# Reordering of ScalarE, VectorE and GpSimd work in the pipelined loop: previous-token products, first layernorm statistics, and the time-mix residual moved to the next trip

A Trainium2 kernel in raw Bass, reviewed for correctness before it was run.

## The reference

~~~python
import numpy as np
import jax
import jax.numpy as jnp
def _softmax(x, axis=-1):
    return jax.nn.softmax(x, axis=axis)
def _gelu(x):
    return jax.nn.gelu(x, approximate=True)
def _silu(x):
    return jax.nn.silu(x)
def _sigmoid(x):
    return jax.nn.sigmoid(x)
def _layernorm(x, axis=-1, eps=1e-05):
    m = jnp.mean(x, axis=axis, keepdims=True)
    v = jnp.var(x, axis=axis, keepdims=True)
    return (x - m) / jnp.sqrt(v + eps)
def _scatter_add(tgt, idx, src, axis=0):
    return tgt.at[idx].add(src)
def _segment_sum(src, seg, n):
    return jax.ops.segment_sum(src, seg, n)
kernel_name = 'mk_vit_tower_postln_d1_tok_img1024_r4_1daa1b'
def setup_inputs(seed: int=0):
    np.random.seed(seed)
    _w = jnp.asarray
    def _rec_inputs():
        import jax
        import jax.numpy as jnp
        _rk = jax.random.key(seed)
        x = -0.00150118 + 0.499729 * jax.random.normal(jax.random.fold_in(_rk, 1), (32, 256, 64, 2), jnp.float32)
        return x
    x = _rec_inputs()
    def _L0_tok_setup():
        import jax, jax.numpy as jnp
        import numpy as np
        import math
        H = 256
        N = 64
        CH = 1
        SEQ_L = 256
        key = jax.random.key(seed)
        k1, k2, k3, k4 = jax.random.split(key, 4)
        log_dt = jax.random.uniform(k1, (H,), dtype=jnp.float32, minval=math.log(0.001), maxval=math.log(0.1))
        inv_A_real = jnp.log(0.5 * jnp.ones((H, N), jnp.float32)) + 0.1 * jax.random.normal(k2, (H, N), dtype=jnp.float32)
        A_imag = jnp.broadcast_to(math.pi * jnp.arange(N, dtype=jnp.float32), (H, N)).copy()
        B_ri = jax.random.normal(k3, (H, N, 2), dtype=jnp.float32) * 0.5
        C_ri = jax.random.normal(k4, (CH, H, N, 2), dtype=jnp.float32) * 0.5
        return {'log_dt': log_dt, 'inv_A_real': inv_A_real, 'A_imag': A_imag, 'B_ri': B_ri, 'C_ri': C_ri, 'L': SEQ_L}
    _L0_tok_all = _L0_tok_setup()
    _L0_tok_in = {k: v for k, v in _L0_tok_all.items() if k in ('log_dt', 'inv_A_real', 'A_imag', 'B_ri')}
    del _L0_tok_all
    def _L0_attn_setup():
        import jax, jax.numpy as jnp
        import numpy as np
        LN_EPS = 1e-05
        WKV_EPS = 1e-08
        NEG_INF = -1e+38
        def _layernorm(x, g, b):
            m = jnp.mean(x, axis=-1, keepdims=True)
            v = jnp.mean(jnp.square(x - m), axis=-1, keepdims=True)
            return (x - m) * jax.lax.rsqrt(v + LN_EPS) * g + b
        def _wkv(w, u, k, v):
            B, T, C = k.shape
            aa0 = jnp.zeros((B, C), k.dtype)
            bb0 = jnp.full((B, C), NEG_INF, k.dtype)
            def step(carry, kv_t):
                aa, bb = carry
                kk, vv = kv_t
                ww = u + kk
                p = jnp.maximum(bb, ww)
                e1 = jnp.exp(bb - p)
                e2 = jnp.exp(ww - p)
                y_t = (e1 * aa + e2 * vv) / (e1 + e2 + WKV_EPS)
                ww = w + bb
                p = jnp.maximum(ww, kk)
                e1 = jnp.exp(ww - p)
                e2 = jnp.exp(kk - p)
                aa = e1 * aa + e2 * vv
                bb = p + jnp.log(e1 + e2 + WKV_EPS)
                return ((aa, bb), y_t)
            (aa, bb), ys = jax.lax.scan(step, (aa0, bb0), (jnp.swapaxes(k, 0, 1), jnp.swapaxes(v, 0, 1)))
            y = jnp.swapaxes(ys, 0, 1)
            new_state = jnp.stack([aa, bb], axis=-1)
            return (y, new_state)
        def _reference_tuple_inner(x, time_decay, time_first, W_tm, g1, b1, tmk, tmv, tmr, W_cm, W_cp, g2, b2, cmk, cmr):
            x_prev = jnp.concatenate([x[:, :1], x[:, :-1]], axis=1)
            kvr = _layernorm(x, g1, b1) @ W_tm
            k, v, r = jnp.split(kvr, 3, axis=-1)
            k = k * tmk + x_prev * (1.0 - tmk)
            v = v * tmv + x_prev * (1.0 - tmv)
            r = jax.nn.sigmoid(r * tmr + x_prev * (1.0 - tmr))
            y, new_state = _wkv(time_decay, time_first, k, v)
            x = x + r * y
            xp = jnp.concatenate([x[:, -1:], x[:, :-1]], axis=1)
            xn = _layernorm(x, g2, b2)
            kk = xn @ W_cm
            cmk4 = jnp.tile(cmk, (1, 1, 4))
            xp4 = jnp.tile(xp, (1, 1, 4))
            kk = kk * cmk4 + xp4 * (1.0 - cmk4)
            rr = jax.nn.sigmoid(xn * cmr + xp * (1.0 - cmr))
            vv = jnp.square(jax.nn.relu(kk)) @ W_cp
            x = x + rr * vv
            return (x, new_state)
        key = jax.random.key(seed)
        ks = jax.random.split(key, 12)
        B, T, C = (8, 512, 256)
        scale = 0.02
        return {'x': jax.random.normal(ks[0], (B, T, C), jnp.float32), 'time_decay': jax.random.uniform(ks[1], (C,), jnp.float32, -1.0, 1.0), 'time_first': jax.random.uniform(ks[2], (C,), jnp.float32, -1.0, 1.0), 'W_tm': jax.random.normal(ks[3], (C, 3 * C), jnp.float32) * scale, 'g1': jnp.ones((C,), jnp.float32), 'b1': jnp.zeros((C,), jnp.float32), 'tmk': jax.random.uniform(ks[4], (1, 1, C), jnp.float32), 'tmv': jax.random.uniform(ks[5], (1, 1, C), jnp.float32), 'tmr': jax.random.uniform(ks[6], (1, 1, C), jnp.float32), 'W_cm': jax.random.normal(ks[7], (C, 4 * C), jnp.float32) * scale, 'W_cp': jax.random.normal(ks[8], (4 * C, C), jnp.float32) * scale, 'g2': jnp.ones((C,), jnp.float32), 'b2': jnp.zeros((C,), jnp.float32), 'cmk': jax.random.uniform(ks[9], (1, 1, C), jnp.float32), 'cmr': jax.random.uniform(ks[10], (1, 1, C), jnp.float32)}
    _L0_attn_all = _L0_attn_setup()
    _L0_attn_in = {k: v for k, v in _L0_attn_all.items() if k in ('time_decay', 'time_first', 'W_tm', 'g1', 'b1', 'tmk', 'tmv', 'tmr', 'W_cm', 'W_cp', 'g2', 'b2', 'cmk', 'cmr')}
    del _L0_attn_all
    def _L0_ffn_setup():
        import jax, jax.numpy as jnp
        import numpy as np
        D_IN, D_HID = (256, 1024)
        def _ternary(key, shape):
            return jax.random.randint(key, shape, -1, 2).astype(jnp.float32)
        def _tlin(x, w, s):
            return jnp.einsum('bsi,oi->bso', x, w) * s
        key = jax.random.key(seed)
        ks = jax.random.split(key, 12)
        inv = lambda fan: 1.0 / np.sqrt(fan).astype(np.float32)
        return {'x': jax.random.normal(ks[0], (4, 512, D_IN), dtype=jnp.float32), 'w1_w': _ternary(ks[1], (D_HID, D_IN)), 'w1_s': jax.random.uniform(ks[2], (D_HID,), dtype=jnp.float32) * inv(D_IN), 'w2_w': _ternary(ks[3], (D_HID, D_IN)), 'w2_s': jax.random.uniform(ks[4], (D_HID,), dtype=jnp.float32) * inv(D_IN), 'h1_w': _ternary(ks[5], (D_HID, D_HID)), 'h1_s': jax.random.uniform(ks[6], (D_HID,), dtype=jnp.float32) * inv(D_HID), 'h2_w': _ternary(ks[7], (D_HID, D_HID)), 'h2_s': jax.random.uniform(ks[8], (D_HID,), dtype=jnp.float32) * inv(D_HID), 'w3_w': _ternary(ks[9], (D_IN, D_HID)), 'w3_s': jax.random.uniform(ks[10], (D_IN,), dtype=jnp.float32) * inv(D_HID)}
    _L0_ffn_all = _L0_ffn_setup()
    _L0_ffn_in = {k: v for k, v in _L0_ffn_all.items() if k in ('w1_w', 'w1_s', 'w2_w', 'w2_s', 'h1_w', 'h1_s', 'h2_w', 'h2_s', 'w3_w', 'w3_s')}
    del _L0_ffn_all
    return {'x': x, 'L0_tok_log_dt': _L0_tok_in['log_dt'], 'L0_tok_inv_A_real': _L0_tok_in['inv_A_real'], 'L0_tok_A_imag': _L0_tok_in['A_imag'], 'L0_tok_B_ri': _L0_tok_in['B_ri'], 'L0_attn_time_decay': _L0_attn_in['time_decay'], 'L0_attn_time_first': _L0_attn_in['time_first'], 'L0_attn_W_tm': _L0_attn_in['W_tm'], 'L0_attn_g1': _L0_attn_in['g1'], 'L0_attn_b1': _L0_attn_in['b1'], 'L0_attn_tmk': _L0_attn_in['tmk'], 'L0_attn_tmv': _L0_attn_in['tmv'], 'L0_attn_tmr': _L0_attn_in['tmr'], 'L0_attn_W_cm': _L0_attn_in['W_cm'], 'L0_attn_W_cp': _L0_attn_in['W_cp'], 'L0_attn_g2': _L0_attn_in['g2'], 'L0_attn_b2': _L0_attn_in['b2'], 'L0_attn_cmk': _L0_attn_in['cmk'], 'L0_attn_cmr': _L0_attn_in['cmr'], 'L0_ffn_w1_w': _L0_ffn_in['w1_w'], 'L0_ffn_w1_s': _L0_ffn_in['w1_s'], 'L0_ffn_w2_w': _L0_ffn_in['w2_w'], 'L0_ffn_w2_s': _L0_ffn_in['w2_s'], 'L0_ffn_h1_w': _L0_ffn_in['h1_w'], 'L0_ffn_h1_s': _L0_ffn_in['h1_s'], 'L0_ffn_h2_w': _L0_ffn_in['h2_w'], 'L0_ffn_h2_s': _L0_ffn_in['h2_s'], 'L0_ffn_w3_w': _L0_ffn_in['w3_w'], 'L0_ffn_w3_s': _L0_ffn_in['w3_s']}
def reference(x, L0_tok_log_dt, L0_tok_inv_A_real, L0_tok_A_imag, L0_tok_B_ri, L0_attn_time_decay, L0_attn_time_first, L0_attn_W_tm, L0_attn_g1, L0_attn_b1, L0_attn_tmk, L0_attn_tmv, L0_attn_tmr, L0_attn_W_cm, L0_attn_W_cp, L0_attn_g2, L0_attn_b2, L0_attn_cmk, L0_attn_cmr, L0_ffn_w1_w, L0_ffn_w1_s, L0_ffn_w2_w, L0_ffn_w2_s, L0_ffn_h1_w, L0_ffn_h1_s, L0_ffn_h2_w, L0_ffn_h2_s, L0_ffn_w3_w, L0_ffn_w3_s):
    import jax
    import jax.numpy as jnp
    def _L0_tok_ref(log_dt, inv_A_real, A_imag, B_ri, C_ri, L):
        import jax, jax.numpy as jnp
        import numpy as np
        import math
        H = 256
        N = 64
        CH = 1
        SEQ_L = 256
        dt = jnp.exp(log_dt)
        A = -jnp.exp(inv_A_real) + 1j * A_imag
        B = B_ri[..., 0] + 1j * B_ri[..., 1]
        C = C_ri[..., 0] + 1j * C_ri[..., 1]
        dtA = A * dt[:, None]
        dA = (1.0 + dtA / 2) / (1.0 - dtA / 2)
        C_term = C * B[None]
        log_dA = jnp.log(dA)
        V = jnp.exp(log_dA[:, :, None] * jnp.arange(L))
        K = 2.0 * jnp.einsum('chn,hnl->chl', C_term, V).real
        return K.astype(jnp.float32)
    def _L0_attn_ref(x, time_decay, time_first, W_tm, g1, b1, tmk, tmv, tmr, W_cm, W_cp, g2, b2, cmk, cmr):
        import jax, jax.numpy as jnp
        import numpy as np
        LN_EPS = 1e-05
        WKV_EPS = 1e-08
        NEG_INF = -1e+38
        def _layernorm(x, g, b):
            m = jnp.mean(x, axis=-1, keepdims=True)
            v = jnp.mean(jnp.square(x - m), axis=-1, keepdims=True)
            return (x - m) * jax.lax.rsqrt(v + LN_EPS) * g + b
        def _wkv(w, u, k, v):
            B, T, C = k.shape
            aa0 = jnp.zeros((B, C), k.dtype)
            bb0 = jnp.full((B, C), NEG_INF, k.dtype)
            def step(carry, kv_t):
                aa, bb = carry
                kk, vv = kv_t
                ww = u + kk
                p = jnp.maximum(bb, ww)
                e1 = jnp.exp(bb - p)
                e2 = jnp.exp(ww - p)
                y_t = (e1 * aa + e2 * vv) / (e1 + e2 + WKV_EPS)
                ww = w + bb
                p = jnp.maximum(ww, kk)
                e1 = jnp.exp(ww - p)
                e2 = jnp.exp(kk - p)
                aa = e1 * aa + e2 * vv
                bb = p + jnp.log(e1 + e2 + WKV_EPS)
                return ((aa, bb), y_t)
            (aa, bb), ys = jax.lax.scan(step, (aa0, bb0), (jnp.swapaxes(k, 0, 1), jnp.swapaxes(v, 0, 1)))
            y = jnp.swapaxes(ys, 0, 1)
            new_state = jnp.stack([aa, bb], axis=-1)
            return (y, new_state)
        def _reference_tuple_inner(x, time_decay, time_first, W_tm, g1, b1, tmk, tmv, tmr, W_cm, W_cp, g2, b2, cmk, cmr):
            x_prev = jnp.concatenate([x[:, :1], x[:, :-1]], axis=1)
            kvr = _layernorm(x, g1, b1) @ W_tm
            k, v, r = jnp.split(kvr, 3, axis=-1)
            k = k * tmk + x_prev * (1.0 - tmk)
            v = v * tmv + x_prev * (1.0 - tmv)
            r = jax.nn.sigmoid(r * tmr + x_prev * (1.0 - tmr))
            y, new_state = _wkv(time_decay, time_first, k, v)
            x = x + r * y
            xp = jnp.concatenate([x[:, -1:], x[:, :-1]], axis=1)
            xn = _layernorm(x, g2, b2)
            kk = xn @ W_cm
            cmk4 = jnp.tile(cmk, (1, 1, 4))
            xp4 = jnp.tile(xp, (1, 1, 4))
            kk = kk * cmk4 + xp4 * (1.0 - cmk4)
            rr = jax.nn.sigmoid(xn * cmr + xp * (1.0 - cmr))
            vv = jnp.square(jax.nn.relu(kk)) @ W_cp
            x = x + rr * vv
            return (x, new_state)
        return _reference_tuple_inner(x, time_decay, time_first, W_tm, g1, b1, tmk, tmv, tmr, W_cm, W_cp, g2, b2, cmk, cmr)[0]
    def _L0_ffn_ref(x, w1_w, w1_s, w2_w, w2_s, h1_w, h1_s, h2_w, h2_s, w3_w, w3_s):
        import jax, jax.numpy as jnp
        import numpy as np
        D_IN, D_HID = (256, 1024)
        def _ternary(key, shape):
            return jax.random.randint(key, shape, -1, 2).astype(jnp.float32)
        def _tlin(x, w, s):
            return jnp.einsum('bsi,oi->bso', x, w) * s
        h = jax.nn.silu(_tlin(x, w1_w, w1_s)) * _tlin(x, w2_w, w2_s)
        h = jax.nn.gelu(_tlin(h, h1_w, h1_s), approximate=False)
        h = jax.nn.gelu(_tlin(h, h2_w, h2_s), approximate=False)
        return _tlin(h, w3_w, w3_s)
    h = _L0_tok_ref(L0_tok_log_dt, L0_tok_inv_A_real, L0_tok_A_imag, L0_tok_B_ri, x, 256)
    h = _layernorm(h + _L0_attn_ref(h, L0_attn_time_decay, L0_attn_time_first, L0_attn_W_tm, L0_attn_g1, L0_attn_b1, L0_attn_tmk, L0_attn_tmv, L0_attn_tmr, L0_attn_W_cm, L0_attn_W_cp, L0_attn_g2, L0_attn_b2, L0_attn_cmk, L0_attn_cmr), axis=-1)
    h = _layernorm(h + _L0_ffn_ref(h, L0_ffn_w1_w, L0_ffn_w1_s, L0_ffn_w2_w, L0_ffn_w2_s, L0_ffn_h1_w, L0_ffn_h1_s, L0_ffn_h2_w, L0_ffn_h2_s, L0_ffn_w3_w, L0_ffn_w3_s), axis=-1)
    return h
_drawn_inputs = setup_inputs
def setup_inputs(seed=0):
    import zlib
    import numpy as np
    out = dict(_drawn_inputs(seed))
    spreads = {'L0_attn_g1': (1.0, 0.2),
     'L0_attn_b1': (0.0, 0.8),
     'L0_attn_g2': (1.0, 0.6),
     'L0_attn_b2': (0.0, 0.545)}
    factors = {'L0_attn_W_cm': 4.143,
     'L0_ffn_w1_w': 8.0,
     'L0_ffn_w1_s': 8.0,
     'L0_ffn_w2_w': 8.0,
     'L0_ffn_w2_s': 8.0,
     'L0_ffn_h1_w': 8.0,
     'L0_ffn_h1_s': 8.0,
     'L0_ffn_h2_w': 8.0,
     'L0_ffn_h2_s': 8.0,
     'L0_ffn_w3_w': 8.0,
     'L0_ffn_w3_s': 8.0}
    for name, (base, spread) in spreads.items():
        noise = np.random.default_rng([zlib.crc32(name.encode()), seed]).standard_normal(out[name].shape)
        drawn = base * np.exp(spread * noise) if base else spread * noise
        out[name] = jnp.asarray(drawn.astype(out[name].dtype))
    for name, factor in factors.items():
        out[name] = (out[name] * factor).astype(out[name].dtype)
    return out
~~~

## The kernel before

This version passed the check below.

Parts that the change does not touch are left out, as marked.

~~~python
from contextlib import ExitStack
import concourse.bass as bass
from concourse import mybir
F32 = mybir.dt.float32
I32 = mybir.dt.int32
F32R = mybir.dt.float32r
ALU = mybir.AluOpType
ACT = mybir.ActivationFunctionType
P = 128
NB = 32
T = 256
C = 256
NS = 64
F = 1024
NT = 8
CH = T // NT
TOK = NB * NT
CT = C // P
FT = F // P
LN = CT * NB
W9 = NT + 1
QP = T // 2
QC = NT // 2
QG = 32
HX = QC * 2 * 16
R16 = 16
LN_EPS = 1e-5
WKV_EPS = 1e-8
NEG_INF = -1e38
SIGMOID, LN_EXP, GELU, SILU = 2, 6, 10, 18
SPLIT = 12
PIECE = 1024
NPIECE = 22
RING = 4
NLO = 88
LO_H1, LO_H2, LO_W3 = 16, 48, 80
COLS = {}
# ... lines 38 to 41 left out
NCOL = sum(n for _, n in COLS.values())
class Line:
    def __init__(self, sem, steps):
        self.sem, self.steps, self.at = sem, steps, 0
# ... lines 46 to 54 left out
def build(nc, c_in, log_dt, a_re, a_im, b_ri, par, w_tm, w_cs, w1, w2, h1, h2, w3, out, tpq, wlo):
    ctx = ExitStack()
    with ctx:
        def sb(name, shape, dt=F32, stack=ctx):
            return stack.enter_context(nc.sbuf_tensor(name, shape, dt))
        def sem(name):
            return ctx.enter_context(nc.semaphore(name))
# ... lines 62 to 90 left out
        x2 = sb("x2", [P, CT, TOK])
        rr = sb("rr", [P, CT, TOK])
        xpc = sb("xpc", [P, CT, TOK])
        kk = sb("kk", [P, 2, 2, TOK])
# ... lines 95 to 109 left out
        EX = sb("EX", [P, 2, QP], stack=setup)
        EN = sb("EN", [P, 2, QP], stack=setup)
        EQ = sb("EQ", [P, 2, QP], stack=setup)
        EI = sb("EI", [P, 2, QP], I32, stack=setup)
        aim = sb("aim", [P, QP], stack=setup)
        Z = sb("Z", [P, 2, QP, 2, 4], stack=setup)
# ... lines 116 to 127 left out
        bank = [ctx.enter_context(nc.psum_tensor(f"bank{i}", [P, 512], F32)) for i in range(8)]
        S_ST, S_CP, S_A, S_G = 4, 5, 6, 7
        GATE = (S_CP, S_G)
# ... lines 131 to 156 left out
            if u >= 2:
                after(eng, c_pool, f"l{u - 2}", n)
            else:
                after(eng, c_pool, f"l{22 + u}", n - 1)
        lnA = t3[:].rearrange("p l t -> p (l t)")
        hs1, rs1 = lnA[:, 0:TOK], lnA[:, TOK:2 * TOK]
        sq1 = e2[:, 1].rearrange("p l t -> p (l t)")[:, 0:CT * TOK].rearrange("p (c n) -> p c n", c=CT)
        junk = hx[:].rearrange("p h c n -> p (h c n)")
        sqB = kk[:, 0]
        sq4 = Vt[:]
        hsB, rsB = kk[:, 1, 0], kk[:, 1, 1]
        ld_w = sem("ld_w")
        ld_tm = sem("ld_tm")
        ld_a = sem("ld_a")
        ld_s = [sem("ld_s0"), sem("ld_s1")]
        ld_p = [sem(f"ld_p{i}") for i in range(RING)]
        put_l = [sem(f"put_l{i}") for i in range(RING)]
        w_hi = sem("w_hi")
        w_lo = sem("w_lo")
        w_nz = sem("w_nz")
        fl_sum = sem("fl_sum")
        fl_set = sem("fl_set")
        lo_in = sem("lo_in")
        lo_used = sem("lo_used")
        put_t = [sem("put_t0"), sem("put_t1")]
        put_o = [sem("put_o0"), sem("put_o1")]
        su_vec = sem("su_vec")
        su_pool = sem("su_pool")
        su_act = sem("su_act")
        su_pe = sem("su_pe")
        g_pool = Line(sem("g_pool"), ["cb_re", "cb_im", "bd0", "bd1", "bd2", "bd3", "vt0", "vu0", "vt1", "vu1"])
        g_vec = Line(sem("g_vec"), [f"{s}{g}" for g in range(2) for s in ("vr", "vs", "vi", "vw")])
        a_pool = Line(sem("a_pool"), ["sum", "sum_sq", "d2"])
        a_pe = Line(sem("a_pe"), ["tok0", "tok1", "mean", "var", "kvr0", "kvr1", "kvr2"])
        a_act = Line(sem("a_act"), ["x_slot", "x", "sq", "kp0", "kp1", "vp0", "vp1", "rp0", "rp1", "lnv", "rstd",
                                    "sig", "d1", "d2", "lns", "ef1", "ef2"])
        a_vec = Line(sem("a_vec"), ["xc", "nt", "nv", "ny", "xn", "xg0", "xg1", "k0", "k1", "v0", "v1", "r0", "r1",
                                    "mc", "m", "d10", "d11", "sc", "s", "bb", "dl0", "dl1", "gm0", "gm1",
                                    "mn", "mx", "ev", "ac", "aa", "den", "n1", "n2", "n3", "rec0", "rec1", "y", "ry", "x1", "x1s"])
        b_pool = Line(sem("b_pool"), ["sum", "sum_sq", "xx", "sum3", "sum_sq3"])
        b_pe = Line(sem("b_pe"), ["mean", "var", "cm0", "cm1", "cp0", "cm2", "cp1", "cm3", "cp2", "cp3",
                                  "mean3", "var3"])
        b_act = Line(sem("b_act"), ["sq", "kp0", "kp1", "rp0", "rp1", "lnv", "rstd", "rr", "sq3", "lnv3", "rstd3"])
        b_vec = Line(sem("b_vec"), ["xc", "nt", "nv", "ny", "xn", "xg0", "xg1", "r0", "r1"]
                     + [s for i in range(4) for s in (f"k{2*i}", f"k{2*i+1}", f"q{i}")]
                     + ["rv", "x2", "xc3", "nt3", "nv3", "ny3", "h", "hi", "lo"])
        c_pool = Line(sem("c_pool"), [f"l{u}" for u in range(24)])
        c_pe = Line(sem("c_pe"), ["w0", "w1"] + [s for m in range(2, 8) for s in (f"w{m}", f"k{m-2}")] + ["k6", "k7"]
                    + ["h20", "h21", "h22", "y0", "y1", "y2", "h23"] + [f"y{m}" for m in range(3, 8)])
        c_act = Line(sem("c_act"), [f"s{m}" for m in range(8)] + [f"g1{m}" for m in range(8)]
                     + [f"g2{m}" for m in range(8)])
        c_vec = Line(sem("c_vec"), [s for m in range(8) for s in (f"g{m}", f"i{m}")] + [f"i{u}" for u in range(8, 24)]
                     + ["y0", "y1"])
        d_pool = Line(sem("d_pool"), ["sum", "sum_sq"])
        d_pe = Line(sem("d_pe"), ["mean", "var"])
        d_act = Line(sem("d_act"), ["sq", "lnv", "rstd"])
        d_vec = Line(sem("d_vec"), ["xc", "nt", "nv", "ny", "o"])
        block = ctx.enter_context(nc.Block())
        def iterations(eng, stages):
            for n in range(4):
                stages(n, n % 2)
            with eng.Fori(4, CH - 3, 2) as n:
                stages(n, 0)
                stages(n + 1, 1)
            for n in range(CH - 2, CH + 3):
                stages(n, n % 2)
        def has(stage, n):
            lag = "ABCD".index(stage)
            return not isinstance(n, int) or 0 <= n - lag < CH
        def more(n):
            return not isinstance(n, int) or n + 1 < CH
        def chunk(dram, n):
            return dram[bass.ds(n, 1)].rearrange("o p x -> (o p) x")
        pieces = []
        for j, (w, W) in enumerate(((w1, W_1), (w2, W_2))):
            for c in range(CT):
                pieces.append((w[:, c], W[:, c],
# ... lines 234 to 342 left out
        def _(eng):
# ... lines 344 to 402 left out
            def a_sum(n, p):
                after(eng, a_act, "x", n)
                after(eng, a_vec, "y", n - 1)
                if isinstance(n, int) and n == 0:
# ... lines 407 to 409 left out
            def a_sum_sq(n, p):
                after(eng, a_act, "sq", n)
                after(eng, a_pe, "mean", n)
                eng.tensor_tensor(hs1, sq1[:, 0], sq1[:, 1], ALU.add).then_inc(*a_pool.step("sum_sq"))
# ... lines 414 to 423 left out
            def b_sum_sq(n, p):
                after(eng, b_act, "sq", n)
                after(eng, b_pe, "mean", n)
                eng.tensor_tensor(hsB, sqB[:, 0], sqB[:, 1], ALU.add).then_inc(*b_pool.step("sum_sq"))
# ... lines 428 to 434 left out
            def b_sum_sq3(n, p):
                after(eng, b_act, "sq3", n)
                after(eng, b_pe, "mean3", n)
                eng.tensor_tensor(hsB, sqB[:, 0], sqB[:, 1], ALU.add).then_inc(*b_pool.step("sum_sq3"))
# ... lines 439 to 445 left out
            def d_sum_sq(n, p):
                after(eng, d_act, "sq", n)
                after(eng, d_pe, "mean", n)
                eng.tensor_tensor(hs4[:], sq4[:, 0], sq4[:, 1], ALU.add).then_inc(*d_pool.step("sum_sq"))
# ... lines 450 to 452 left out
            g_re(0, 0)
            g_im(0, 0)
            g_re(0, 1)
            g_im(0, 1)
            def lows(n, a, b):
                if has("C", n):
                    for u in range(a, b):
                        c_low(n - 2, u)
            def stages(n, p):
                A, B, D = has("A", n), has("B", n), has("D", n)
                a, b, d = (n, p), (n - 1, 1 - p), (n - 3, 1 - p)
                if isinstance(n, int) and n == 2:
                    eng.wait_ge(fl_set, 1)
                    with eng.If(eng.value_load(flag_i[0:1, 0:1], min_val=0, max_val=1)):
                        for i in range(NPIECE):
                            eng.wait_ge(ld_p[i % RING], slot_value(i % RING) + 16 * (i // RING + 1))
                            eng.tensor_tensor(st[:, i % RING], st[:, i % RING], pieces[i][1], ALU.subtract).then_inc(w_lo, 1)
                if A:
                    a_sum(*a)
                if B:
                    b_sum(*b)
                if D:
                    d_sum(*d)
                lows(n, 0, 2)
                if B:
                    b_sum_sq(*b)
                lows(n, 2, 3)
                if D:
                    d_sum_sq(*d)
                lows(n, 3, 4)
                if A and more(n):
                    wait_a(n + 1)
                    g_products(n + 1)
                    g_modes(n + 1)
                lows(n, 4, 5)
                if A:
                    a_sum_sq(*a)
                lows(n, 5, 8)
                if A and more(n):
                    g_re(n + 1, 0)
                    g_im(n + 1, 0)
                lows(n, 8, 16)
                if A:
                    a_d2(*a)
                if B:
                    b_xx(*b)
                if A and more(n):
                    g_re(n + 1, 1)
                    g_im(n + 1, 1)
                lows(n, 16, 18)
                if B:
                    b_sum3(*b)
                lows(n, 18, 20)
                if B:
                    b_sum_sq3(*b)
                lows(n, 20, 24)
            iterations(eng, stages)
        @block.scalar
        def _(eng):
            k = 0
            def did(ins):
                nonlocal k
                k += 1
                ins.then_inc(su_act, 1)
            def tables(which):
                eng.add_instruction(mybir.InstLoadActFuncSet(
                    name=nc.get_next_instruction_name(), act_func_set_id=which,
                    engine=mybir.EngineType.Activation, ins=[], outs=[]))
            def load_piece(i):
                if i >= RING:
                    eng.wait_ge(w_nz, i - RING + 1)
                eng.dma_start(st[:, i % RING], pieces[i][0]).then_inc(ld_p[i % RING], 16)
# ... lines 525 to 556 left out
            assert k == SG0_DONE
            def rstd(line, lnv, rst, n, dst, stat=S_ST):
                eng.activation(dst, bank[stat][:, TOK:2 * TOK], ACT.Ln, bias=eps_c[:, 0:1]).then_inc(*line.step(lnv))
                after(eng, line, lnv, n)
                eng.activation(dst, dst, ACT.Exp, scale=-0.5).then_inc(*line.step(rst))
            def a_x(n, p):
                after(eng, a_act, "rp1", n - 1)
                if isinstance(n, int) and n == 0:
                    eng.wait_ge(su_act, X0_DONE)
                eng.activation(xw[:, p, :, 0], xw[:, 1 - p, :, NT], ACT.Copy).then_inc(*a_act.step("x_slot"))
                after(eng, a_pe, "tok1", n)
                after(eng, b_pool, "xx", n - 2)
                src = bank[S_A][:].rearrange("p (c t b) -> p c t b", c=CT, b=NB)
                dst = cur(xw[:, p]).rearrange("p (c b) t -> p c t b", c=CT)
                eng.activation(dst, src, ACT.Copy).then_inc(*a_act.step("x"))
            def a_sq(n, p):
                after(eng, a_vec, "xc", n)
                eng.activation(sq1, xn[:], ACT.Square).then_inc(*a_act.step("sq"))
            def a_prev(n, p):
                after(eng, a_act, "x", n)
                after(eng, a_vec, "ry", n - 1)
                if isinstance(n, int) and n == 0:
                    eng.wait_ge(su_vec, A0_DONE)
                for name, w, tm in (("kp", kw, "tmk"), ("vp", vw, "tmv"), ("rp", rw, "tmr")):
                    for h in range(CT):
                        eng.activation(cur(half(w[:], h)), prv(half(xw[:, p], h)), ACT.Copy,
                                       scale=one_minus(tm, h)).then_inc(*a_act.step(f"{name}{h}"))
            def a_rstd(n, p):
                tables(LN_EXP)
                after(eng, a_pe, "var", n)
                rstd(a_act, "lnv", "rstd", n, rs1)
            def a_exp(n, p):
                after(eng, a_vec, "d11", n)
                eng.activation(cur(e1[:, 0]), cur(e1[:, 0]), ACT.Exp).then_inc(*a_act.step("d1"))
                after(eng, a_pool, "d2", n)
                eng.activation(cur(e2[:, 0]), cur(e2[:, 0]), ACT.Exp).then_inc(*a_act.step("d2"))
                after(eng, a_vec, "s", n)
                eng.activation(t3[:], sw[:], ACT.Ln, bias=eps_c[:, 1:2]).then_inc(*a_act.step("lns"))
                after(eng, a_vec, "mx", n)
                eng.activation(cur(e1[:]), cur(e1[:]), ACT.Exp).then_inc(*a_act.step("ef1"))
                eng.activation(cur(e2[:]), cur(e2[:]), ACT.Exp, scale=-1.0).then_inc(*a_act.step("ef2"))
            def a_sig(n, p):
                after(eng, a_vec, "r1", n)
                eng.activation(cur(rw[:]), cur(rw[:]), ACT.Sigmoid).then_inc(*a_act.step("sig"))
            def b_sq(n, p):
                after(eng, b_vec, "xc", n)
                eng.activation(sqB, xn2[:], ACT.Square).then_inc(*b_act.step("sq"))
            def b_prev(n, p):
                after(eng, b_vec, "x2", n - 1)
                for h in range(CT):
                    eng.activation(win1(xpc[:, h]), prv(half(x1w[:, p], h)), ACT.Copy,
                                   scale=one_minus("cmk", h)).then_inc(*b_act.step(f"kp{h}"))
                for h in range(CT):
                    eng.activation(win1(rr[:, h]), prv(half(x1w[:, p], h)), ACT.Copy,
                                   scale=one_minus("cmr", h)).then_inc(*b_act.step(f"rp{h}"))
            def b_rstd(n, p):
                after(eng, b_pe, "var", n)
                rstd(b_act, "lnv", "rstd", n, rsB)
            def b_sig(n, p):
                after(eng, b_vec, "r1", n)
                eng.activation(rr[:], rr[:], ACT.Sigmoid).then_inc(*b_act.step("rr"))
            def b_sq3(n, p):
                after(eng, b_vec, "xc3", n)
                eng.activation(sqB, x2[:], ACT.Square).then_inc(*b_act.step("sq3"))
            def b_rstd3(n, p):
                tables(LN_EXP)
                after(eng, b_pe, "var3", n)
                rstd(b_act, "lnv3", "rstd3", n, rsB)
            def c_silu(n, m):
                after(eng, c_pe, f"w{m}", n)
                if m >= 2:
                    after(eng, c_vec, f"g{m - 2}", n)
                else:
                    after(eng, c_vec, f"g{m + 6}", n - 1)
                eng.activation(sil[:, m % 2], bank[GATE[m % 2]][:, 0:TOK], ACT.Silu,
                               scale=col("s1", m)).then_inc(*c_act.step(f"s{m}"))
            def c_gelu(n, layer, m):
                u = 8 * layer + m
                after(eng, c_pe, "k7" if layer == 1 else f"h2{m // 2}", n)
                gt_free(eng, n, u)
                eng.activation(gt[:, u % 2], bank[m // 2][:, (m % 2) * TOK:(m % 2 + 1) * TOK], ACT.Gelu,
                               scale=col("sh1" if layer == 1 else "sh2", m)).then_inc(*c_act.step(f"g{layer}{m}"))
            def d_sq(n, p):
                after(eng, d_vec, "xc", n)
                if has("A", n + 3):
                    after(eng, g_vec, "vw1", n + 3)
                eng.activation(sq4, hres[:, p], ACT.Square).then_inc(*d_act.step("sq"))
            def d_rstd(n, p):
                after(eng, d_pe, "var", n)
                rstd(d_act, "lnv", "rstd", n, rs4[:], S_A)
            def stages(n, p):
                A, B, Cc, D = has("A", n), has("B", n), has("C", n), has("D", n)
                a, b, d = (n, p), (n - 1, 1 - p), (n - 3, 1 - p)
                def silu(*tiles):
                    if Cc:
                        for m in tiles:
                            c_silu(n - 2, m)
                if A:
                    a_x(*a)
                if Cc:
                    tables(SILU)
                silu(0, 1)
                if B:
                    b_sq(*b)
                silu(2)
                if D:
                    d_sq(*d)
                if B:
                    b_prev(*b)
                silu(3, 4)
                if B or D:
                    tables(LN_EXP)
                if B:
                    b_rstd(*b)
                if D:
                    d_rstd(*d)
                if Cc:
                    tables(SILU)
                silu(5)
                if A:
                    a_sq(*a)
                    a_prev(*a)
                silu(6, 7)
                if A:
                    a_rstd(*a)
                if Cc:
                    tables(GELU)
                    for m in range(8):
                        c_gelu(n - 2, 1, m)
                if A or B:
                    tables(SIGMOID)
                if A:
                    a_sig(*a)
                if B:
                    b_sig(*b)
                if A:
                    tables(LN_EXP)
                    a_exp(*a)
                if Cc:
                    tables(GELU)
                    for m in range(4):
                        c_gelu(n - 2, 2, m)
                if B:
                    b_sq3(*b)
                if Cc:
                    for m in range(4, 6):
                        c_gelu(n - 2, 2, m)
                if B:
                    b_rstd3(*b)
                if Cc:
                    tables(GELU)
                    for m in range(6, 8):
                        c_gelu(n - 2, 2, m)
            iterations(eng, stages)
        @block.vector
        def _(eng):
            k = 0
            def did(ins, then=None):
                nonlocal k
                k += 1
# ... lines 717 to 827 left out
            def g_re(n, g):
                V = Vr[:, 2 * g:2 * g + 2]
# ... lines 830 to 838 left out
            def g_im(n, g):
                V = Vi[:, 2 * g:2 * g + 2]
# ... lines 841 to 858 left out
            def a_norm(n, p):
                after(eng, a_act, "rstd", n)
                newton(a_vec, n, rs1, hs1)
                eng.scalar_tensor_tensor(xn[:], xn[:], -0.5, both(rs1), ALU.mult, ALU.mult).then_inc(*a_vec.step("xn"))
# ... lines 863 to 866 left out
            def a_mix(n, j):
                name, w, tm = (("k", kw, "tmk"), ("v", vw, "tmv"), ("r", rw, "tmr"))[j]
                after(eng, a_act, "rp1", n)
                after(eng, a_pe, f"kvr{j}", n)
                for h in range(CT):
# ... lines 872 to 886 left out
            def wkv_sum(n, p):
                after(eng, a_act, "d2", n)
                after(eng, a_vec, "sc", n)
                eng.tensor_tensor_scan(flat(sw[:]), flat(e1[:, 0]), flat(e2[:, 0]), 0.0, ALU.mult, ALU.add).then_inc(*a_vec.step("s"))
            def wkv_bb(n, p):
                after(eng, a_act, "lns", n)
                eng.tensor_tensor(t3[:], t3[:], mw[:], ALU.add).then_inc(*a_vec.step("bb"))
                after(eng, a_vec, "bb", n)
                for i, (name, s) in enumerate((("dl", lambda h: col("w", h)), ("gm", lambda h: negu[:, h:h + 1]))):
                    for h in range(CT):
                        eng.scalar_tensor_tensor(cur(half(e1[:, i], h)), prv(half(t3[:], h)), s(h), cur(half(kw[:], h)),
                                                 ALU.add, ALU.subtract).then_inc(*a_vec.step(f"{name}{h}"))
                after(eng, a_vec, "gm1", n)
                eng.tensor_scalar(cur(e2[:]), cur(e1[:]), 0.0, None, ALU.max).then_inc(*a_vec.step("mn"))
                after(eng, a_vec, "mn", n)
                eng.tensor_scalar(cur(e1[:]), cur(e1[:]), 0.0, None, ALU.min).then_inc(*a_vec.step("mx"))
            def wkv_aa(n, p):
                after(eng, a_act, "ef2", n)
                eng.tensor_tensor(cur(e2[:, 0]), cur(e2[:, 0]), cur(vw[:]), ALU.mult).then_inc(*a_vec.step("ev"))
                eng.tensor_copy(e2[:, 0, :, 0], aw[:, :, NT]).then_inc(*a_vec.step("ac"))
                after(eng, a_vec, "ac", n)
                eng.tensor_tensor_scan(flat(aw[:]), flat(e1[:, 0]), flat(e2[:, 0]), 0.0, ALU.mult, ALU.add).then_inc(*a_vec.step("aa"))
                eng.scalar_tensor_tensor(cur(t3[:]), cur(e1[:, 1]), WKV_EPS, cur(e2[:, 1]), ALU.add, ALU.add).then_inc(*a_vec.step("den"))
            def wkv_num(n, p):
                after(eng, a_vec, "den", n)
                eng.tensor_tensor(cur(e1[:, 1]), cur(e1[:, 1]), prv(aw[:]), ALU.mult).then_inc(*a_vec.step("n1"))
                eng.tensor_tensor(cur(e2[:, 1]), cur(e2[:, 1]), cur(vw[:]), ALU.mult).then_inc(*a_vec.step("n2"))
                after(eng, a_vec, "n2", n)
                eng.tensor_tensor(cur(e1[:, 1]), cur(e1[:, 1]), cur(e2[:, 1]), ALU.add).then_inc(*a_vec.step("n3"))
            def wkv_rec(n, h):
                after(eng, a_vec, "den", n)
                w = cur(half(t3[:], h))
                eng.reciprocal(w, w).then_inc(*a_vec.step(f"rec{h}"))
            def wkv_out(n, p):
                after(eng, a_vec, "rec1", n)
                eng.tensor_tensor(cur(e1[:, 1]), cur(e1[:, 1]), cur(t3[:]), ALU.mult).then_inc(*a_vec.step("y"))
                after(eng, a_act, "sig", n)
                after(eng, a_vec, "y", n)
                eng.tensor_tensor(cur(e1[:, 1]), cur(e1[:, 1]), cur(rw[:]), ALU.mult).then_inc(*a_vec.step("ry"))
                after(eng, a_vec, "ry", n)
                after(eng, b_pool, "xx", n - 2)
                after(eng, b_act, "rp1", n - 2)
                after(eng, a_vec, "x1s", n - 1)
                eng.tensor_tensor(cur(x1w[:, p]), cur(e1[:, 1]), cur(xw[:, p]), ALU.add).then_inc(*a_vec.step("x1"))
                eng.tensor_copy(x1w[:, p, :, 0], x1w[:, 1 - p, :, NT]).then_inc(*a_vec.step("x1s"))
            def b_center(n, p):
                after(eng, b_pe, "mean", n)
                after(eng, b_pe, "cm3", n - 1)
                x = cur(x1w[:, p]).rearrange("p (c b) t -> p c b t", c=CT)
                m = win1(bank[S_ST][:, 0:TOK]).unsqueeze(1).broadcast_to([P, CT, NB, NT])
                eng.tensor_tensor(xn2[:].rearrange("p c (b t) -> p c b t", t=NT), x, m, ALU.subtract).then_inc(*b_vec.step("xc"))
            def b_norm(n, p):
                after(eng, b_act, "rstd", n)
                newton(b_vec, n, rsB, hsB)
                eng.scalar_tensor_tensor(xn2[:], xn2[:], -0.5, both(rsB), ALU.mult, ALU.mult).then_inc(*b_vec.step("xn"))
                after(eng, b_vec, "xn", n)
                for h in range(CT):
                    eng.tensor_scalar(xn2[:, h], xn2[:, h], col("g2", h), col("b2", h), ALU.mult,
                                      ALU.add).then_inc(*b_vec.step(f"xg{h}"))
                after(eng, b_vec, "xg1", n)
                after(eng, b_act, "rp1", n)
                for h in range(CT):
                    eng.scalar_tensor_tensor(rr[:, h], xn2[:, h], col("cmr", h), rr[:, h], ALU.mult,
                                             ALU.add).then_inc(*b_vec.step(f"r{h}"))
            def b_relu(n, i):
                after(eng, b_pe, f"cm{i}", n)
                if i >= 2:
                    after(eng, b_pe, f"cp{i - 2}", n)
                for h in range(CT):
                    eng.scalar_tensor_tensor(kk[:, i % 2, h], bank[S_A][:, h * TOK:(h + 1) * TOK], col("cmk", h), xpc[:, h],
                                             ALU.mult, ALU.add).then_inc(*b_vec.step(f"k{2 * i + h}"))
                after(eng, b_vec, f"k{2 * i + 1}", n)
                eng.scalar_tensor_tensor(kk[:, i % 2], kk[:, i % 2], 0.0, kk[:, i % 2], ALU.max,
                                         ALU.mult).then_inc(*b_vec.step(f"q{i}"))
            def b_res(n, p):
                after(eng, b_pe, "cp3", n)
                after(eng, b_act, "rr", n)
                eng.tensor_tensor(rr[:], bank[S_CP][:].rearrange("p (c n) -> p c n", c=CT), rr[:], ALU.mult).then_inc(*b_vec.step("rv"))
                after(eng, b_pool, "xx", n)
                after(eng, b_vec, "rv", n)
                eng.tensor_tensor(x2[:], x2[:], rr[:], ALU.add).then_inc(*b_vec.step("x2"))
            def b_center3(n, p):
                after(eng, b_pe, "mean3", n)
                after(eng, b_pool, "sum3", n)
                eng.tensor_tensor(x2[:], x2[:], both(bank[S_ST][:, 0:TOK]), ALU.subtract).then_inc(*b_vec.step("xc3"))
            def b_out(n, p):
                after(eng, b_act, "rstd3", n)
                newton(b_vec, n, rsB, hsB, "3")
                if not (isinstance(n, int) and n < 2):
# ... lines 976 to 1007 left out
            def d_center(n, p):
                after(eng, d_pe, "mean", n)
                eng.tensor_tensor(hres[:, p], hres[:, p], both(bank[S_A][:, 0:TOK]), ALU.subtract).then_inc(*d_vec.step("xc"))
            def d_out(n, p):
                after(eng, d_act, "rstd", n)
                newton(d_vec, n, rs4[:], hs4[:], stat=S_A)
                eng.scalar_tensor_tensor(hres[:, p], hres[:, p], -0.5, both(rs4[:]), ALU.mult,
                                         ALU.mult).then_inc(*d_vec.step("o"))
            def set_flag():
                eng.wait_ge(w_nz, NPIECE)
                eng.tensor_reduce(flag[:, NPIECE:NPIECE + 1], flag[:, 0:NPIECE], mybir.AxisListType.X,
                                  ALU.max).then_inc(w_nz, 1)
                eng.wait_ge(w_nz, NPIECE + 1)
                eng.tensor_scalar(flag[:, NPIECE:NPIECE + 1], flag[:, NPIECE:NPIECE + 1], 0.0, None,
                                  ALU.not_equal).then_inc(w_nz, 1)
                eng.wait_ge(fl_sum, 1)
                eng.tensor_scalar(flag[:, NPIECE + 1:], bank[S_G][:, 0:1], 0.0, None, ALU.not_equal).then_inc(w_nz, 1)
                eng.wait_ge(w_nz, NPIECE + 3)
                eng.tensor_copy(flag_i[:], flag[:, NPIECE + 1:]).then_inc(fl_set, 1)
            for g in range(2):
                g_re(0, g)
                g_im(0, g)
            def stages(n, p):
                nonlocal k
                A, B, Cc, D = has("A", n), has("B", n), has("C", n), has("D", n)
                a, b, c, d = (n, p), (n - 1, 1 - p), (n - 2, p), (n - 3, 1 - p)
                def gates(*tiles):
                    if Cc:
                        for m in tiles:
                            c_gate(n - 2, m)
                def highs(*tiles):
                    if Cc:
                        for u in tiles:
                            c_high(n - 2, u)
                if isinstance(n, int) and n == CH:
                    after(eng, a_vec, "x1s", CH - 1)
                    did(eng.tensor_copy(x1w[:, 1, :, NT], x1_first[:]))
                    assert k == X1_FIXED
                gates(0, 1)
                if B:
                    b_center(*b)
                gates(2)
                if D:
                    d_center(*d)
                gates(3, 4)
                if B:
                    b_norm(*b)
                gates(5)
                if A:
                    a_center(*a)
                gates(6)
                if D:
                    d_out(*d)
                gates(7)
                if A:
                    a_norm(*a)
                if B:
                    b_relu(n - 1, 0)
                if A and more(n):
                    g_re(n + 1, 0)
                if A:
                    a_mix(n, 0)
                highs(8, 9)
                if A and more(n):
                    g_im(n + 1, 0)
                if A:
                    a_mix(n, 1)
                highs(10, 11)
                if A:
                    a_mix(n, 2)
                highs(12, 13, 14, 15)
                if A:
                    wkv_max(*a)
                if B:
                    b_relu(n - 1, 1)
                if A and more(n):
                    g_re(n + 1, 1)
                if A:
                    wkv_sum(*a)
                if B:
                    b_relu(n - 1, 2)
                if A:
                    wkv_bb(*a)
                if B:
                    b_relu(n - 1, 3)
                if A:
                    wkv_aa(*a)
                highs(16, 17)
                if B:
                    b_res(*b)
                if A and more(n):
                    g_im(n + 1, 1)
                highs(18)
                if A:
                    wkv_num(*a)
                highs(19)
                if B:
                    b_center3(*b)
                highs(20, 21)
                if A:
                    wkv_rec(n, 0)
                if B:
                    b_out(*b)
                highs(22, 23)
                if A:
                    wkv_rec(n, 1)
                    wkv_out(*a)
                if Cc:
                    c_res(*c)
                if isinstance(n, int) and n == 1:
                    set_flag()
            iterations(eng, stages)
        @block.tensor
        def _(eng):
            def mm(out_, w, x, start, stop, **kws):
                return eng.matmul(out_, w, x, start=start, stop=stop, **kws)
            eng.wait_ge(su_vec, V0_DONE)
            eng.wait_ge(su_pool, BD0_DONE)
            for h in range(CT):
                s = slice(h * P, (h + 1) * P)
                mm(bank[S_A][:, 64 * h:64 * h + 64], Vr[:, 0, s], bd[:, 0, 0], True, False)
                last = mm(bank[S_A][:, 64 * h:64 * h + 64], Vi[:, 0, s], bd[:, 0, 1], False, True)
            last.then_inc(su_pe, 1)
            eng.wait_ge(su_vec, HS0_DONE)
            mm(bank[S_ST][:, 0:NB], mean_w[:], hs1[:, 0:NB], True, True).then_inc(su_pe, 1)
            eng.wait_ge(su_vec, HQ0_DONE)
            mm(bank[S_ST][:, TOK:TOK + NB], mean_w[:], hs1[:, 0:NB], True, True).then_inc(su_pe, 1)
            eng.wait_ge(su_vec, XN0_DONE)
            eng.wait_ge(ld_tm, 16)
            for o in range(6):
                for c in range(CT):
                    last = mm(bank[S_A][:, o * NB:(o + 1) * NB], W_tm[:, c, o * P:(o + 1) * P], xn[:, c, 0:NB],
                              c == 0, c == CT - 1)
            last.then_inc(su_pe, 1)
            def a_tok(n, g):
                if g == 0:
                    if isinstance(n, int) and n == 0:
                        eng.wait_ge(su_vec, A0_DONE)
                    after(eng, g_pool, "bd3", n)
                    after(eng, a_act, "x", n - 1)
                    after(eng, b_vec, "k7", n - 2)
                after(eng, g_vec, f"vw{g}", n)
                for h in range(CT):
                    for q in range(2):
# ... lines 1152 to 1176 left out
            def d_mean(n, p):
                after(eng, d_pool, "sum", n)
                if has("A", n + 3):
                    after(eng, a_act, "x", n + 3)
                if has("B", n + 2):
                    after(eng, b_vec, "k7", n + 1)
# ... lines 1183 to 1210 left out
            def b_cm(n, i):
                if i == 0:
                    after(eng, b_vec, "xg1", n)
                    if has("A", n + 1):
                        after(eng, a_act, "x", n + 1)
                    after(eng, d_vec, "nv", n - 2)
                    after(eng, b_vec, "k7", n - 1)
# ... lines 1218 to 1378 left out
BM_DONE = 2
# ... lines 1380 to 1382 left out
_Z = BM_DONE + 5 + 1 + 9 + 6 + 1 + 11 + 28
TG_DONE = [_Z + 21, _Z + 43, _Z + 64, _Z + 85]
# ... lines 1385 to 1392 left out
def kernel(**inputs):
# ... lines 1394 to 1430 left out
    args = [nc.dram_tensor(k, v.shape, F32, kind="ExternalInput").ap() for k, v in arrays.items()]
    args.append(nc.dram_tensor("out", (CH, P, CT * TOK), F32, kind="ExternalOutput").ap())
    args.append(nc.dram_tensor("tpq", (CH, P, 2 * HX), F32, kind="Internal").ap())
    args.append(nc.dram_tensor("wlo", (NLO, P, C), F32, kind="Internal").ap())
# ... lines 1435 to 1439 left out
~~~

## The change

The change shortens the critical path through each software-pipelined trip. On ScalarE, the channel-mix previous-token products move up between the first two SiLU tiles, and the time-mix ones move behind the layernorm rstd. On VectorE, `wkv_out` is split so that the residual `x1`/`x1s` runs as `wkv_res` early in the following trip, and `wkv_out` itself runs after `c_res`. The step lists of `a_act` and `b_act` are rewritten to match, and GpSimd takes one more low-part tile before `a_sum_sq`.

~~~diff
--- before.py
+++ after.py
@@ -187,17 +187,17 @@
         g_pool = Line(sem("g_pool"), ["cb_re", "cb_im", "bd0", "bd1", "bd2", "bd3", "vt0", "vu0", "vt1", "vu1"])
         g_vec = Line(sem("g_vec"), [f"{s}{g}" for g in range(2) for s in ("vr", "vs", "vi", "vw")])
         a_pool = Line(sem("a_pool"), ["sum", "sum_sq", "d2"])
         a_pe = Line(sem("a_pe"), ["tok0", "tok1", "mean", "var", "kvr0", "kvr1", "kvr2"])
-        a_act = Line(sem("a_act"), ["x_slot", "x", "sq", "kp0", "kp1", "vp0", "vp1", "rp0", "rp1", "lnv", "rstd",
+        a_act = Line(sem("a_act"), ["x_slot", "x", "sq", "lnv", "rstd", "kp0", "kp1", "vp0", "vp1", "rp0", "rp1",
                                     "sig", "d1", "d2", "lns", "ef1", "ef2"])
         a_vec = Line(sem("a_vec"), ["xc", "nt", "nv", "ny", "xn", "xg0", "xg1", "k0", "k1", "v0", "v1", "r0", "r1",
                                     "mc", "m", "d10", "d11", "sc", "s", "bb", "dl0", "dl1", "gm0", "gm1",
                                     "mn", "mx", "ev", "ac", "aa", "den", "n1", "n2", "n3", "rec0", "rec1", "y", "ry", "x1", "x1s"])
         b_pool = Line(sem("b_pool"), ["sum", "sum_sq", "xx", "sum3", "sum_sq3"])
         b_pe = Line(sem("b_pe"), ["mean", "var", "cm0", "cm1", "cp0", "cm2", "cp1", "cm3", "cp2", "cp3",
                                   "mean3", "var3"])
-        b_act = Line(sem("b_act"), ["sq", "kp0", "kp1", "rp0", "rp1", "lnv", "rstd", "rr", "sq3", "lnv3", "rstd3"])
+        b_act = Line(sem("b_act"), ["kp0", "kp1", "rp0", "rp1", "sq", "lnv", "rstd", "rr", "sq3", "lnv3", "rstd3"])
         b_vec = Line(sem("b_vec"), ["xc", "nt", "nv", "ny", "xn", "xg0", "xg1", "r0", "r1"]
                      + [s for i in range(4) for s in (f"k{2*i}", f"k{2*i+1}", f"q{i}")]
                      + ["rv", "x2", "xc3", "nt3", "nv3", "ny3", "h", "hi", "lo"])
         c_pool = Line(sem("c_pool"), [f"l{u}" for u in range(24)])
@@ -483,12 +483,12 @@
                 if A and more(n):
                     wait_a(n + 1)
                     g_products(n + 1)
                     g_modes(n + 1)
-                lows(n, 4, 5)
+                lows(n, 4, 6)
                 if A:
                     a_sum_sq(*a)
-                lows(n, 5, 8)
+                lows(n, 6, 8)
                 if A and more(n):
                     g_re(n + 1, 0)
                     g_im(n + 1, 0)
                 lows(n, 8, 16)
@@ -654,16 +654,17 @@
                 if A:
                     a_x(*a)
                 if Cc:
                     tables(SILU)
-                silu(0, 1)
+                silu(0)
+                if B:
+                    b_prev(*b)
+                silu(1)
                 if B:
                     b_sq(*b)
                 silu(2)
                 if D:
                     d_sq(*d)
-                if B:
-                    b_prev(*b)
                 silu(3, 4)
                 if B or D:
                     tables(LN_EXP)
                 if B:
@@ -674,12 +675,12 @@
                     tables(SILU)
                 silu(5)
                 if A:
                     a_sq(*a)
+                silu(6, 7)
+                if A:
+                    a_rstd(*a)
                     a_prev(*a)
-                silu(6, 7)
-                if A:
-                    a_rstd(*a)
                 if Cc:
                     tables(GELU)
                     for m in range(8):
                         c_gelu(n - 2, 1, m)
@@ -922,8 +923,9 @@
                 eng.tensor_tensor(cur(e1[:, 1]), cur(e1[:, 1]), cur(t3[:]), ALU.mult).then_inc(*a_vec.step("y"))
                 after(eng, a_act, "sig", n)
                 after(eng, a_vec, "y", n)
                 eng.tensor_tensor(cur(e1[:, 1]), cur(e1[:, 1]), cur(rw[:]), ALU.mult).then_inc(*a_vec.step("ry"))
+            def wkv_res(n, p):
                 after(eng, a_vec, "ry", n)
                 after(eng, b_pool, "xx", n - 2)
                 after(eng, b_act, "rp1", n - 2)
                 after(eng, a_vec, "x1s", n - 1)
@@ -1038,13 +1040,16 @@
                 def highs(*tiles):
                     if Cc:
                         for u in tiles:
                             c_high(n - 2, u)
+                gates(0)
+                if B:
+                    wkv_res(*b)
                 if isinstance(n, int) and n == CH:
                     after(eng, a_vec, "x1s", CH - 1)
                     did(eng.tensor_copy(x1w[:, 1, :, NT], x1_first[:]))
                     assert k == X1_FIXED
-                gates(0, 1)
+                gates(1)
                 if B:
                     b_center(*b)
                 gates(2)
                 if D:
@@ -1110,11 +1115,12 @@
                     b_out(*b)
                 highs(22, 23)
                 if A:
                     wkv_rec(n, 1)
-                    wkv_out(*a)
                 if Cc:
                     c_res(*c)
+                if A:
+                    wkv_out(*a)
                 if isinstance(n, int) and n == 1:
                     set_flag()
             iterations(eng, stages)
         @block.tensor
~~~

## The check

The check is the build for the chip, then a run in the instruction-level simulator with its race detector on. The run must end, and the outputs must be finite and agree with the reference within bounds. The ways it can end:

A. it passes
B. a data race: two accesses to the same memory (SBUF, PSUM or DRAM) that nothing orders, a PSUM bank conflict among them
C. a semaphore race: a wait that different increments can meet, or an increment or clear that is not ordered with a wait and can change what the wait sees
D. deadlock or hang: instructions wait on each other for ever, whether the build finds the cycle, the simulator stops, or the run times out
E. NaN or inf turns up in an output or on the way
F. wrong values: finite, but they differ from the reference by more than the check allows
G. a read of memory that was never written or still holds another tile's data, or an access out of bounds
H. the build refuses the kernel: no space, an operand or instruction that the hardware rules do not allow, or a check of the builder such as low-precision accumulation
I. the chip stops the program with an error

## The review, before the run

Trips are numbered t. Stage A handles chunk t, B handles t-1, C handles t-2 and D handles t-3.

**Least trusted: `x1w` between VectorE and ScalarE.**
- Writer: VectorE `x1` writes `cur(x1w[:, p])` and `x1s` writes column 0. Both now run in `wkv_res(*b)`, in trip t after `gates(0)`.
- Reader: ScalarE `b_prev` reads `prv(half(x1w[:, p], h))` for the same chunk t-1.
- The only wait in `b_prev` is `after(eng, b_vec, "x2", n - 1)`. That is x2 of chunk t-2, issued in trip t-1. It protects `xpc` and `rr` from overwriting and says nothing about `x1w`.
- Before the change, `b_sq` preceded `b_prev` on ScalarE. Its `after(eng, b_vec, "xc", n)` carried the order, because `b_center` reads the finished `x1w` after `x1s`. Now `b_prev` comes first and `b_sq` follows `silu(1)`.

Other routes that could order the pair:
- `a_x(t)` waits for `rp1(t-1)`, `tok1(t)` and `xx(t-2)`. `tok1` cannot depend on `x1(t-1)` through the B sums. GpSimd issues `a_sum(t)`, which needs `x(t)` and so `tok1(t)`, before `b_sum(t-1)`.
- `silu(0)` waits for `w0` and an old gate. VectorE issues `x1(t-1)` after `gates(0)`, and gate 0 must consume that SiLU result. The write therefore comes after `silu(0)`, not before it.
- The end of trip t-1 on ScalarE waits for `mx` and `var3`, both upstream of `ry`.

No route remains. The pair is already exposed in trip 1, where stage C is absent. ScalarE runs `a_x(1)` and then `b_prev(0)`, whose x2 wait names chunk -1 and should be empty.

After `vw1(1)`, VectorE still has n1, n2, n3, two reciprocals, y and ry before `x1(0)`. That is five 512-element and two 256-element operations, roughly 4 µs. `tok1` plus one 512-column copy is probably shorter, so the read may really come first and see unwritten or stale bytes. Whatever the timing, nothing orders the two. As the Trainium skill's "Trainium Architecture — The Big Picture" says, engines run independent streams that synchronise only through semaphores.

**Checked and found safe:**
- Reuse of `x1w[:, p]` two chunks later: `wkv_res` keeps its waits on `xx(n-2)`, `rp1(n-2)` and `x1s(n-1)`.
- `xw[:, p]` read by the later `x1`: `a_x` overwrites it only after `xx(n-2)`, which needs that chunk's `x1`.
- `e1[:, 1]` held across the trip boundary: its next visible writer is `gm` in `wkv_bb`, later on VectorE and behind the wait for `bb`, which is issued after `x1`.
- `t3` as `hs1`: `a_sum` waits for `y(n-1)`, the last reader of the reciprocal; `x1` does not touch it.
- `kw`, `vw`, `rw`: `a_prev` keeps `ry(n-1)`, and `a_mix` waits for `rp1` explicitly, so losing "rstd implies rp1" costs nothing there.
- `xpc` and `rr`: `b_norm` still waits for `rp1(n)` before using them.
- Step order: `a_act` runs x_slot, x, sq, lnv, rstd, kp0..rp1, sig; `b_act` runs kp0..rp1, sq, lnv, rstd. Both lists match the code. `a_vec` still issues ry, x1, x1s, then the next xc. Its carried phase is the same at loop entry, back edge and exit.
- Counts: `wkv_res` runs under B for t = 1..32, giving 32 chunks. At t = 32 the `x1_first` copy follows `x1s(31)`.
- Table sets: Copy and Square are filler functions; `a_rstd` still loads `LN_EXP`.
- GpSimd `lows(n, 4, 6)`: tile 5 needs gate 5, which precedes `a_center`; no cycle appears.

**Open:** the TensorE stage order is not shown. A B mean placed before `w0` would close a cycle through `gates(0)`, but only from trip 2. The `x1w` conflict occurs in trip 1. An early read of unwritten `x1w` could instead surface as NaN or as an uninitialised read.

Chances: A 3%, B 78%, C 1%, D 4%, E 6%, F 2%, G 5%, H 1%, I 0%.

Forecast: B.

## The result

The version read memory that it had not written, or went out of bounds.

~~~text
RuntimeError: Attempt to read data for sbuf tensor x1w (id: 30) accessed memory that's uninitialized
~~~

## The repair

A later version passed the same check. Against the failing version:

~~~diff
--- before.py
+++ after.py
@@ -596,18 +596,19 @@
                 eng.activation(cur(e1[:]), cur(e1[:]), ACT.Exp).then_inc(*a_act.step("ef1"))
                 eng.activation(cur(e2[:]), cur(e2[:]), ACT.Exp, scale=-1.0).then_inc(*a_act.step("ef2"))
             def a_sig(n, p):
                 after(eng, a_vec, "r1", n)
                 eng.activation(cur(rw[:]), cur(rw[:]), ACT.Sigmoid).then_inc(*a_act.step("sig"))
             def b_sq(n, p):
                 after(eng, b_vec, "xc", n)
                 eng.activation(sqB, xn2[:], ACT.Square).then_inc(*b_act.step("sq"))
             def b_prev(n, p):
+                after(eng, a_vec, "x1s", n)
                 after(eng, b_vec, "x2", n - 1)
                 for h in range(CT):
                     eng.activation(win1(xpc[:, h]), prv(half(x1w[:, p], h)), ACT.Copy,
                                    scale=one_minus("cmk", h)).then_inc(*b_act.step(f"kp{h}"))
                 for h in range(CT):
                     eng.activation(win1(rr[:, h]), prv(half(x1w[:, p], h)), ACT.Copy,
                                    scale=one_minus("cmr", h)).then_inc(*b_act.step(f"rp{h}"))
             def b_rstd(n, p):
                 after(eng, b_pe, "var", n)
@@ -649,23 +650,21 @@
                 a, b, d = (n, p), (n - 1, 1 - p), (n - 3, 1 - p)
                 def silu(*tiles):
                     if Cc:
                         for m in tiles:
                             c_silu(n - 2, m)
                 if A:
                     a_x(*a)
                 if Cc:
                     tables(SILU)
-                silu(0)
+                silu(0, 1)
                 if B:
                     b_prev(*b)
-                silu(1)
-                if B:
                     b_sq(*b)
                 silu(2)
                 if D:
                     d_sq(*d)
                 silu(3, 4)
                 if B or D:
                     tables(LN_EXP)
                 if B:
                     b_rstd(*b)
~~~

## Which parts matter

Each of these was run through the same check:

- only the part of the repair at lines 605 to 605 (from `after(eng, b_vec, "x2", n - 1)`) of the failing version: passed the check
- only the part of the repair at lines 658 to 662 (from `silu(0)`) of the failing version: read memory that it had not written, or went out of bounds, as before

## Why

**The fault.** `b_prev` on ScalarE reads `prv(half(x1w[:, p], h))` for both halves. Its only wait is `after(eng, b_vec, "x2", n - 1)`. That protects `xpc` and `rr`, which `b_prev` overwrites, and says nothing about when `x1w` has been written.

Before the change two facts covered the gap. `x1` and `x1s` were issued inside `wkv_out`, near the end of the previous trip on VectorE, ahead of `b_center`. On ScalarE `b_sq` ran before `b_prev`, and its `after(eng, b_vec, "xc", n)` waited for `b_center`, which follows `x1s` in VectorE's order. The change put `b_prev` in front of `b_sq` and moved `x1`/`x1s` into `wkv_res`, in the same trip as the read. The borrowed wait now comes after the read it used to protect.

**How the message comes about.** Stage B first runs in trip 1: `stages(1, 1)` gives `b = (0, 0)`.
- ScalarE runs `a_x(1)`, skips the SiLU tiles because C is absent, and reaches `b_prev(0)`. The wait there names chunk -1; the body of `after` is left out, but no such chunk exists to wait for.
- `a_x(1)` waits for `tok1` of chunk 1, which waits for `vw1` of chunk 1. VectorE issues that in `g_im(1, 1)` during trip 0, ahead of `wkv_num`.
- From there VectorE still owes n1, n2, n3, rec0, rec1, y and ry before `x1` of chunk 0. ScalarE has only to wait for `tok1`, which TensorE computes, and run one copy.

The read can therefore come first, and slot 0 of `x1w` has no earlier chunk in it. The tool stops there: "Attempt to read data for sbuf tensor x1w (id: 30) accessed memory that's uninitialized". In trip 2 slot 1 is exposed in the same way. From trip 3 a slot holds the chunk of two trips earlier, so a lost race would read old data rather than unwritten bytes.

**The repair.** The line `after(eng, a_vec, "x1s", n)` in `b_prev` removes the fault; alone it passed. `x1s` is issued after `x1` on the same line, so its count covers both writes, in every trip. This is the missing dependency itself, so it cures the fault and does not merely silence the check. It closes no cycle: `wkv_res` sits after `gates(0)`, which needs `silu(0)`, and ScalarE issues that before `b_prev`.

The other part turns `silu(0)` into `silu(0, 1)` and lets `b_sq` follow `b_prev` directly. Alone it failed as before. Without stage C it leaves trip 1 unchanged, and in later trips `c_silu` waits for `w1` and an old gate, not for `x1s`. It is scheduling and has nothing to do with the fault.

**Not settled.** The message names neither the instruction nor the trip. `b_prev` is pinned by the run with its one wait added; trip 1 is inferred from the code. Nor does the output show why the race detector did not speak first; a read that executes before any write of that slot would explain it.

## On a chip

It would do harm on a chip whenever ScalarE gets there first: `xpc` and `rr` would be built from leftover bytes or from the chunk of two trips earlier, and nothing in the code shown prevents that. This rests on the waits in the code and on the Trainium skill's "Trainium Architecture — The Big Picture", which says that engines run in parallel and meet only at semaphores. Whether the read would win on a chip is not shown.

## The review in hindsight

The review named the cause exactly, down to the `x2` wait that does not cover `x1w` and the lost cover from `b_sq`, but chose B with 78% and gave G 5%.

The sentence "Whatever the timing, nothing orders the two." is right; the step that went wrong was to go from it straight to B. For the question of how it fails first, timing was probably the deciding matter. The review had just estimated about 4 µs of VectorE work against one matmul group and a copy, and concluded that the read "may really come first and see unwritten or stale bytes". It had also placed the conflict in trip 1.

Put together, these point to G. Trip 1 is the first use of slot 0, with no older chunk in it. A read that truly precedes the first write meets the uninitialised-memory check on the spot, whereas a race, as the check words it, takes two accesses. The review assumed without argument that the race detector would speak first, and left the other outcome to one closing sentence. Whether the setup filled `x1w` lies in lines left out, so some doubt was fair, but not 5%.

## What to carry to other kernels

When a step is moved ahead of its neighbour on one engine, list which of the buffers it reads or overwrites were protected only by the neighbour's wait, and give the moved step its own waits, covering every earlier access of each that it depends on. Check this again when the producer moves to a later trip in the same change. To tell how a missing order will show, look at the first trip that uses the buffer: if the reader is likely to arrive before the first write, as here, the simulator may stop at an uninitialised read and report no race.
